# A change to a kernel

A Trainium2 kernel in Tile for eight cores. Each change is traced through the code before it is run; then its result is given, and at the end why.

## The inputs

From the reference program:

~~~python
kernel_name = 'mk_perceiver_d1_seqx_r2_19bc0a'
~~~

The reference program's inputs, by name, type and shape, before any split over the cores:

~~~text
x: bfloat16 [8, 64, 512]
ctx_1024: bfloat16 [8, 1601, 512]
L0_xattn_Wq: bfloat16 [512, 512]
L0_xattn_bq: bfloat16 [512]
L0_xattn_Wk: bfloat16 [512, 512]
L0_xattn_bk: bfloat16 [512]
L0_xattn_Wv: bfloat16 [512, 512]
L0_xattn_bv: bfloat16 [512]
L0_xattn_Wo: bfloat16 [512, 512]
L0_xattn_bo: bfloat16 [512]
L0_attn_W_qkv: bfloat16 [512, 1536]
L0_attn_b_qkv: bfloat16 [1536]
L0_attn_W_out: bfloat16 [512, 512]
L0_attn_b_out: bfloat16 [512]
L0_ffn_w_gate: bfloat16 [1408, 512]
L0_ffn_w_up: bfloat16 [1408, 512]
L0_ffn_w_down: bfloat16 [512, 1408]
~~~

## The kernel

This version passes the check below.

~~~python
import math
import ml_dtypes
import numpy as np
from concourse import bass, mybir
from concourse.libnrt import PhysicalAddress, get_dma_mask_from_physical, logical_to_physical_core_id
BF = mybir.dt.bfloat16
F32 = mybir.dt.float32
F16 = mybir.dt.float16
I16 = mybir.dt.int16
ACT = mybir.ActivationFunctionType
ALU = mybir.AluOpType
AXX = mybir.AxisListType.X
GROUPS = [list(range(8))]
ET = mybir.EngineType
AX = ("core_a", "core_b", "hbm")
D, T, H, I = 512, 64, 16, 1408
IS = I // 8
HALF_I = I // 2
GN = (96, 80)
HBLK = ((128, 128, 128), (128, 128, 64))
EPS = 1e-5
FLOOR = 1e-12
SC = 2.0**14
MAGIC = 1.5 * 2.0**23 * 512.0
BIG = 3.0e38
def input_shard_spec():
    return {
        "x": (AX, None, None),
        "ctx_1024": (AX, None, None),
        "L0_ffn_w_gate": (AX, None),
        "L0_ffn_w_up": (AX, None),
        "L0_ffn_w_down": (AX, None),
    }
def _dft():
    t = np.arange(T)
    r = np.arange(T)
    k = np.where(r <= 32, r, r - 32)
    ang = 2 * np.pi * np.outer(t, k) / T
    cosr = (r <= 32)[None, :]
    f1 = np.where(cosr, np.cos(ang), np.sin(ang)) / T
    f2 = np.where(cosr, np.sin(ang), np.cos(ang)) / T
    f2[:, [0, 32]] = 0.0
    w = np.where((k == 0) | (k == 32), 1.0, 2.0)[:, None]
    cosm = w * np.cos(ang.T) / T
    sinm = w * np.sin(ang.T) / T
    sgn = np.where(r <= 32, 1.0, -1.0)[:, None]
    sinm[[0, 32]] = 0.0
    a = np.concatenate([cosm, -sgn * sinm], 0) / (D // H) * T * T
    b = np.concatenate([cosm, sgn * sinm], 0) * T
    return f1, f2, a, b
def kernel(tc, ins, outs):
    nc = tc.nc
    out = outs[0]
    bf = ml_dtypes.bfloat16
    f1, f2, a_m, b_m = _dft()
    f_np = np.concatenate([f1, f1, f2], 1).astype(np.float16)
    pair = (np.arange(128)[:, None] % 64 == np.arange(128)[None, :] % 64).astype(np.float32)
    half_np = np.zeros((128, 2), np.float32)
    half_np[:64, 0] = 1.0
    half_np[64:, 1] = 1.0
    c32_np = np.concatenate([pair / D, a_m, half_np, T * np.eye(128)[:, :16]], 1).astype(np.float32)
    f_d = nc.inline_tensor(f_np, name="c_f")
    c32_d = nc.inline_tensor(c32_np, name="c_32")
    id_d = nc.inline_tensor(np.eye(128).astype(bf), name="c_id")
    b_d = nc.inline_tensor(b_m.astype(np.float16), name="c_b")
    def wview(ap):
        return ap.rearrange("(c p) n -> p c n", p=128)
    with (
        tc.sbuf_pool(name="sb", bufs=1) as sb,
        tc.psum_pool(name="pb", bufs=3) as pb,
        tc.psum_pool(name="pt", bufs=1) as ptp,
        tc.psum_pool(name="pw", bufs=1) as pwp,
        tc.psum_pool(name="psm", bufs=1) as psm,
        tc.psum_pool(name="pdm", bufs=1) as pdm,
    ):
        _n = [0]
        def S(shape, dt, name):
            return sb.tile(shape, dt, name=name)
        def PB(shape=(128, 512), dt=F32):
            _n[0] += 1
            return pb.tile(list(shape), dt, name=f"pb{_n[0]}", tag="pb")
        sm_bank = [psm.tile([128, 512], F32, name=f"sm{b}") for b in range(2)]
        dm_bank = pdm.tile([128, 512], F32, name="dm_bank")
        _c = [0, 0]
        def PS(p, n, b):
            o = _c[b]
            _c[b] += n
            return sm_bank[b][0:p, o:o + n]
        gath = S([128, 2, 4, 256], BF, "gath")
        wall = [S([128, 8, 8 * GN[gi]], BF, f"wall{gi}") for gi in range(2)]
        wsend = [S([128, 4, 2 * GN[gi]], BF, f"wsend{gi}") for gi in range(2)]
        wdall = S([128, 8, 6 * 128], BF, "wdall")
        wdsend = S([128, 6, 128], BF, "wdsend")
        raw = S([128, 3, 512], BF, "raw")
        rawd = S([128, HALF_I], BF, "rawd")
        eps_t = S([128, 1], F32, "eps_t")
        epf_t = S([128, 1], F32, "epf_t")
        onec = S([128, 1], BF, "onec")
        mx = S([H, 8], F32, "mx")
        scr = S([128, 512], BF, "scr")
        bx = S([128, 5, D], BF, "bx")
        bqkv = S([128, 3 * D], BF, "bqkv")
        row = S([128, 320], BF, "row")
        sdrow = S([128, T], F16, "sdrow")
        warm_t = S([128, D], BF, "warm_t")
        x_t = S([T, D], BF, "x_t")
        ctx_t = S([T, D], BF, "ctx_t")
        f_t = S([T, 192], F16, "f_t")
        c32 = S([128, 128 + 64 + 2 + 16], F32, "c32")
        ident_t = S([128, 128], BF, "ident")
        b_t = S([128, T], F16, "b_t")
        wk_t = S([128, 4, D], BF, "wk_t")
        wq_t = S([128, 4, D], BF, "wq_t")
        wv_t = S([128, 4, D], BF, "wv_t")
        wo_t = S([128, 4, D], BF, "wo_t")
        wqkv_t = S([128, 4, 3 * D], BF, "wqkv_t")
        wout_t = S([128, 4, D], BF, "wout_t")
        bout_b = S([128, 256], BF, "bout_b")
        pairD = c32[:, 0:128]
        a_t = c32[:, 128:192]
        hsel = c32[:, 192:194]
        eye16 = c32[0:16, 194:210]
        ident = ident_t[:]
        e1, e2, ones1 = row[:, 0:128], row[:, 128:256], row[:, 256:320]
        def warm(k, n=512):
            for _ in range(k):
                nc.tensor.matmul(dm_bank[:, 0:n], warm_t[:, 0:128], warm_t[:, 0:n], start=True, stop=True)
        with (
            tc.collective(replica_groups=GROUPS, shared_outs=[gath[:], wall[0][:], wall[1][:], wdall[:]], sems=5) as cc,
            tc.manual_schedule(engines={ET.PE, ET.Activation, ET.DVE, ET.Pool}),
        ):
            sem_gu = cc.sems[0:2]
            sem_d, sem_o = cc.sems[2], cc.sems[3:5]
            g, u, d = ins["L0_ffn_w_gate"], ins["L0_ffn_w_up"], ins["L0_ffn_w_down"]
            nc.sync.dma_start(out=x_t[:], in_=ins["x"][0])
            nc.scalar.dma_start(out=ctx_t[:], in_=ins["ctx_1024"][0, 0:T])
            nc.sync.dma_start(out=wk_t[:], in_=wview(ins["L0_xattn_Wk"][:]))
            wq_v = wview(ins["L0_xattn_Wq"][:])
            nc.sync.dma_start(out=wq_t[:, :, 0:256], in_=wq_v[:, :, 0:256])
            nc.sync.dma_start(out=wq_t[:, :, 256:512], in_=wq_v[:, :, 256:512])
            nc.sync.dma_start(out=c32[:], in_=c32_d[:])
            nc.sync.dma_start(out=raw[0:96, 0, :], in_=g[0:96, :])
            nc.sync.dma_start(out=raw[96:128, 0, :], in_=u[0:32, :])
            nc.sync.dma_start(out=wv_t[:], in_=wview(ins["L0_xattn_Wv"][:]))
            nc.sync.dma_start(out=raw[0:64, 1, :], in_=u[32:96, :])
            nc.sync.dma_start(out=raw[64:128, 1, :], in_=g[96:160, :])
            nc.sync.dma_start(out=wo_t[:], in_=wview(ins["L0_xattn_Wo"][:]))
            nc.sync.dma_start(out=raw[0:16, 2, :], in_=g[160:176, :])
            nc.sync.dma_start(out=raw[16:96, 2, :], in_=u[96:176, :])
            wqkv_v = wview(ins["L0_attn_W_qkv"][:])
            for k in (1, 2, 0):
                nc.sync.dma_start(out=wqkv_t[:, :, k * D:(k + 1) * D], in_=wqkv_v[:, :, k * D:(k + 1) * D])
            for h in range(2):
                nc.sync.dma_start(out=rawd[h * 64:(h + 1) * 64, :], in_=d[:, h * HALF_I:(h + 1) * HALF_I])
            nc.sync.dma_start(out=wout_t[:], in_=wview(ins["L0_attn_W_out"][:]))
            nc.vector.memset(eps_t[:], EPS)
            nc.vector.memset(bx[:, 0:2, :], 0.0)
            nc.vector.memset(warm_t[:], 0.0)
            nc.vector.memset(row[:], 0.0)
            nc.vector.memset(row[0:1, 0:1], 1.0)
            nc.vector.memset(row[0:1, 64:65], 1.0)
            nc.vector.memset(row[0:1, 128:129], 1.0)
            nc.vector.memset(row[0:1, 256:320], 1.0)
            nc.vector.memset(bx[:, 2:5, :], 0.0)
            nc.scalar.activation(scr[:, 0:1], eps_t[:], ACT.Sqrt)
            warm(5)
            nc.gpsimd.dma_start(out=f_t[:], in_=f_d[:])
            for i, nme in ((1, "bk"), (0, "bq"), (2, "bv"), (3, "bo")):
                nc.gpsimd.dma_start(out=bx[0:1, i, :], in_=ins["L0_xattn_" + nme][:].unsqueeze(0))
            nc.gpsimd.dma_start(out=bx[0:1, 4, :], in_=ins["L0_attn_b_out"][:].unsqueeze(0))
            nc.gpsimd.dma_start(out=b_t[:], in_=b_d[:])
            nc.gpsimd.dma_start(out=ident_t[:], in_=id_d[:])
            nc.gpsimd.memset(bqkv[:], 0.0)
            nc.gpsimd.dma_start(out=bqkv[0:1, :], in_=ins["L0_attn_b_qkv"][:].unsqueeze(0))
            nc.gpsimd.memset(wdsend[64:128, 5, :], 0.0)
            nc.gpsimd.memset(gath[:], 0.0)
            class Quant:
                def __init__(self, src, out_bf, nq, nb, tag, p=128, floor=FLOOR * SC, unit=1.0):
                    self.src, self.out, self.floor, self.p, self.unit = src, out_bf, floor, p, unit
                    self.am, self.sc, self.iv = [S([128, nq, nb], F32, v + tag)[0:p] for v in ("am", "sc", "iv")]
                    self.yt = S([128, nq, nb, 16], F16, "y" + tag)
                    self.y = self.yt[0:p]
                    self.shape = [p, nq, nb, 16]
                def bc(self, ap):
                    return ap.unsqueeze(3).to_broadcast(self.shape)
                def reduce(self, b=slice(None)):
                    nc.vector.tensor_reduce(self.am[:, :, b], self.src[:, :, b], AXX, ALU.max, apply_absolute_value=True)
                def f0(self):
                    nc.vector.tensor_scalar(self.sc, self.am, SC / 6.0 / self.unit, self.floor, ALU.mult, ALU.max)
                def f1(self):
                    nc.vector.reciprocal(self.iv, self.sc)
                def factors(self):
                    self.f0()
                    self.f1()
                def scale(self, eng, b=slice(None)):
                    y, src, iv = self.y[:, :, b], self.src[:, :, b], self.bc(self.iv)[:, :, b]
                    if self.unit == 1.0:
                        eng.tensor_tensor(y, src, iv, ALU.mult)
                    else:
                        eng.scalar_tensor_tensor(y, src, 1.0 / self.unit, iv, ALU.mult, ALU.mult)
                def round(self, exact_ties=False, cols=slice(None)):
                    yi = self.yt[0:self.p].rearrange("p q b k -> p (q b k)").bitcast(I16)[:, cols]
                    if exact_ties:
                        nc.vector.tensor_scalar(yi, yi, 255.0, None, ALU.add)
                        nc.vector.tensor_scalar(yi, yi, -512, None, ALU.bitwise_and)
                    else:
                        nc.vector.tensor_scalar(yi, yi, MAGIC, MAGIC, ALU.add, ALU.subtract)
                def rescale(self, eng, b=slice(None)):
                    eng.tensor_tensor(self.out[:, :, b], self.y[:, :, b], self.bc(self.sc)[:, :, b], ALU.mult)
            def v1(ap):
                return ap.rearrange("p (q b k) -> p q b k", q=1, k=16)
            rq_t = S([128, 3, 512], BF, "rq_t")
            WN = (128, 128, 96)
            W = [Quant(v1(raw[0:n, p, :]), v1(rq_t[0:n, p, :]), 1, 32, f"w{p}", p=n) for p, n in enumerate(WN)]
            rd_t = [S([128, 4 * GN[gi]], BF, f"rd{gi}") for gi in range(2)]
            rd_v = rawd[:].rearrange("p (q b k) -> p q b k", q=4, k=16)
            DQ = [
                Quant(rd_v[:, :, gi * 6:gi * 6 + GN[gi] // 16, :], rd_t[gi][:].rearrange("p (q b k) -> p q b k", q=4, k=16),
                      4, GN[gi] // 16, f"d{gi}")
                for gi in range(2)
            ]
            wps = {}
            def wtr(p):
                n = WN[p]
                ps = pwp.tile([128, 4, 128], BF, name=f"ptw{p}", tag="pw")
                for c in range(4):
                    nc.tensor.transpose(ps[:, c, 0:n], rq_t[0:n, p, c * 128:(c + 1) * 128], ident[0:n, 0:n])
                wps[p] = ps
            def wcopy(p, part=0):
                ps = wps[p]
                if p == 0:
                    nc.scalar.copy(wsend[0][:, :, 0:128], ps[:])
                elif p == 1 and part == 0:
                    nc.scalar.copy(wsend[0][:, :, 128:192], ps[:, :, 0:64])
                elif p == 1:
                    nc.scalar.copy(wsend[1][:, :, 0:64], ps[:, :, 64:128])
                else:
                    nc.scalar.copy(wsend[1][:, :, 64:160], ps[:, :, 0:96])
            def wcast(gi):
                inc = cc.remote_dma_broadcast_einops(
                    wall[gi][:], wsend[gi][:].rearrange("p c n -> p (c n)"), remote_sem=sem_gu[gi], repeat="R p f -> S p R f")
                return lambda: cc.wait_inc(sem_gu[gi], inc, acquire=[wall[gi][:]])
            def dtr(gi):
                ps = pwp.tile([128, 3, 128], BF, name=f"ptd{gi}", tag="pw")
                for b, n in enumerate(HBLK[gi]):
                    nc.tensor.transpose(ps[0:n, b, :], rd_t[gi][:, b * 128:b * 128 + n], ident)
                wps[3 + gi] = ps
            def dcopy(gi):
                ps = wps[3 + gi]
                if gi == 0:
                    nc.scalar.copy(wdsend[:, 0:3, :], ps[:])
                else:
                    nc.scalar.copy(wdsend[:, 3:5, :], ps[:, 0:2, :])
                    nc.scalar.copy(wdsend[0:64, 5, :], ps[0:64, 2, :])
            def pqf(ap):
                return ap.rearrange("k (p q f) -> k q p f", p=2, q=2)
            def half_mm(terms, ps=None, start=True, stop=True):
                ps = ps or PB((128, 256))
                for i, (lhs, w) in enumerate(terms):
                    for q in range(2):
                        nc.tensor.matmul(ps[q * 64:(q + 1) * 64, :].rearrange("t (p f) -> t p f", p=2), lhs, pqf(w)[:, q],
                                         start=start and i == 0, stop=stop and i == len(terms) - 1)
                return ps
            st = S([T, 6], F32, "st")
            mv = S([T, 2], F32, "mv")
            rs1 = S([T, 1], F32, "rs1")
            xn1 = S([T, D], F16, "xn1")
            nc.vector.bn_stats(out=st[:], in_=x_t[:])
            nc.vector.bn_aggr(out=mv[:], in_=st[:])
            nc.scalar.activation(rs1[:], mv[:, 1:2], ACT.Sqrt, bias=eps_t[0:T])
            nc.vector.reciprocal(rs1[:], rs1[:])
            nc.vector.tensor_scalar(xn1[:], x_t[:], mv[:, 0:1], rs1[:], ALU.subtract, ALU.mult)
            def dft(src, f, name, copy):
                ps = PB((128, 4, 128))
                for c in range(4):
                    nc.tensor.matmul(ps[:, c, :], src[:, c * 128:(c + 1) * 128], f, start=True, stop=True)
                r = S([128, 4, 128], F16, name)
                copy(r[:], ps[:])
                return r
            def proj(fT, w, e, bias, k0=0, n=D):
                ps = PB((128, n))
                ks = slice(k0, k0 + n)
                for c in range(4):
                    nc.tensor.matmul(ps[:], fT[:, c, :], w[:, c, ks], start=(c == 0), stop=False)
                nc.tensor.matmul(ps[:], e, bias[:, ks], start=False, stop=True)
                return ps
            nc.vector.memset(epf_t[:], EPS * (FLOOR * SC) ** 2)
            nc.vector.memset(onec[:], 1.0)
            nc.vector.memset(sdrow[:], 0.0)
            cF = dft(ctx_t, f_t[:, 64:192], "cF", nc.scalar.copy)
            warm(1)
            nc.scalar.activation(scr[0:T, 0:1], rs1[:], ACT.Exp, scale=0.0)
            xF = dft(xn1, f_t[:, 0:128], "xF", nc.vector.tensor_copy)
            kf_ps = [proj(cF, wk_t, e2, bx[:, 1, :], k * 256, 256) for k in range(2)]
            kf = S([128, D], F32, "kf")
            for k in range(2):
                nc.scalar.copy(kf[:, k * 256:(k + 1) * 256], kf_ps[k][:])
            qf_ps = [proj(xF, wq_t, e1, bx[:, 0, :], k * 256, 256) for k in range(2)]
            pr = S([128, D], F32, "pr")
            gm = S([128, H], F32, "gm")
            for k in range(2):
                ks = slice(k * 256, (k + 1) * 256)
                nc.vector.tensor_tensor(pr[:, ks], qf_ps[k][:], kf[:, ks], ALU.mult)
                nc.vector.tensor_reduce(gm[:, k * 8:(k + 1) * 8], pr[:, ks].rearrange("p (h d) -> p h d", d=32), AXX, ALU.add)
            warm(3)
            corr, corr_e = PS(H, T, 0), PS(H, T, 1)
            for o in (corr, corr_e):
                nc.tensor.matmul(o, gm[:], a_t, start=True, stop=True)
            W[0].reduce()
            bb_ps = PB((128, 256))
            half_mm([(ones1, bx[:, 4, :])], bb_ps)
            nc.scalar.copy(bout_b[:], bb_ps[:])
            x2_ps = ptp.tile([128, 256], F32, name="x2_ps", tag="pt")
            half_mm([(ident[0:T, 0:T], x_t[:]), (ones1, bx[:, 3, :])], x2_ps, stop=False)
            vf_ps = [proj(cF, wv_t, e2, bx[:, 2, :], k * 256, 256) for k in range(2)]
            vf = S([128, D], F16, "vf")
            nc.vector.max(mx[:], corr)
            nmx = S([H, 1], F32, "nmx")
            nc.vector.tensor_scalar(nmx[:], mx[:, 0:1], -1.0, None, ALU.mult)
            nc.vector.memset(mx[:, 4:8], BIG)
            mr = S([H, T], F32, "mr")
            nc.vector.match_replace(mr[:], mx[:], corr, BIG)
            W[0].f0()
            ex = S([H, T], F32, "ex")
            nc.scalar.activation(ex[:], corr_e, ACT.Exp, bias=nmx[:])
            for k in range(2):
                nc.scalar.copy(vf[:, k * 256:(k + 1) * 256], vf_ps[k][:])
            cw = S([H, T], F32, "cw")
            sm = S([H, 1], F32, "sm")
            nc.vector.scalar_tensor_tensor(cw[:], mr[:], BIG, ex[:], ALU.is_ge, ALU.mult, accum_out=sm[:])
            rsm = S([H, 1], F32, "rsm")
            nc.vector.reciprocal(rsm[:], sm[:])
            dg = S([H, H], F32, "dg")
            nc.vector.tensor_scalar(dg[:], eye16, rsm[:], None, ALU.mult)
            W[0].f1()
            W[0].scale(nc.gpsimd)
            cT_ps = PS(T, H, 1)
            nc.tensor.matmul(cT_ps, cw[:], dg[:], start=True, stop=True)
            cT = S([T, H], F16, "cT")
            nc.vector.tensor_copy(cT[:], cT_ps)
            warm(1)
            cf_ps = PS(128, H, 0)
            nc.tensor.matmul(cf_ps, f_t[:, 0:128], cT[:], start=True, stop=True)
            warm(2)
            yf = S([128, D], F16, "yf")
            oT = S([128, 4, T], F16, "oT")
            for k in range(2):
                ks = slice(k * 256, (k + 1) * 256)
                nc.vector.tensor_tensor(
                    yf[:, ks].rearrange("p (h d) -> p h d", d=32), vf[:, ks].rearrange("p (h d) -> p h d", d=32),
                    cf_ps[:, k * 8:(k + 1) * 8].unsqueeze(2).to_broadcast([128, 8, 32]), ALU.mult)
                oT_ps = PB((128, 2, T))
                for c in range(2):
                    kc = 2 * k + c
                    nc.tensor.matmul(oT_ps[:, c, :], yf[:, kc * 128:(kc + 1) * 128], b_t[:], start=True, stop=True)
                nc.scalar.copy(oT[:, 2 * k:2 * k + 2, :], oT_ps[:])
                if k == 0:
                    warm(1)
            nc.scalar.activation(scr[:, 1:2], oT[:, 3, 0:1], ACT.Sqrt, scale=0.0)
            W[0].round(True)
            W[0].rescale(nc.gpsimd)
            W[1].reduce()
            x2 = S([128, 256], F32, "x2")
            s2 = S([128, 2], F32, "s2")
            half_mm([(oT[:, c, :], wo_t[:, c, :]) for c in range(4)], x2_ps, start=False)
            wtr(0)
            wcopy(0)
            nc.vector.tensor_scalar(x2[:], x2_ps[:], 1.0, 0.0, ALU.mult, ALU.add, accum_out=s2[:, 0:1])
            W[1].factors()
            W[1].scale(nc.gpsimd)
            x2b = S([128, 256], F32, "x2b")
            nc.gpsimd.tensor_tensor(x2b[:], x2[:], bout_b[:], ALU.add)
            m2_ps = PS(128, 1, 1)
            nc.tensor.matmul(m2_ps, pairD, s2[:, 0:1], start=True, stop=True)
            xc = S([128, 256], BF, "xc")
            nc.vector.tensor_scalar(xc[:], x2[:], m2_ps, None, ALU.subtract)
            nc.scalar.activation(scr[:, 0:256], xc[:], ACT.Square, accum_out=s2[:, 1:2])
            W[2].reduce(slice(0, 16))
            def transpose2(src, name):
                ps = ptp.tile([128, 2, 128], BF, name="pt_" + name, tag="pt")
                for c in range(2):
                    nc.tensor.transpose(ps[:, c, :], src[:, c * 128:(c + 1) * 128], ident)
                r = S([128, 2, 128], BF, name)
                nc.vector.tensor_copy(r[:], ps[:])
                return lambda kc: r[:, kc // 2, (kc % 2) * 64:(kc % 2 + 1) * 64]
            xcT = transpose2(xc, "xcT")
            vr_ps = PS(128, 66, 0)
            nc.tensor.matmul(vr_ps[0:1, 0:64], s2[:, 1:2], pairD[:, 0:64], start=True, stop=True)
            nc.scalar.activation(sdrow[0:1, :], vr_ps[0:1, 0:64], ACT.Sqrt, bias=eps_t[0:1])
            def qkv_terms(k):
                cols = slice(k * D, (k + 1) * D)
                return [(xcT(c), wqkv_t[:, c, cols]) for c in range(4)] + [(sdrow[:], bqkv[:, cols])]
            k_ps = half_mm(qkv_terms(1))
            W[2].reduce(slice(16, 32))
            W[1].round(True)
            W[1].rescale(nc.gpsimd)
            W[2].factors()
            W[2].scale(nc.gpsimd)
            vt = qkv_terms(2)
            v_ps = half_mm(vt[:2], stop=False)
            nc.tensor.matmul(vr_ps[:, 64:65], pairD, s2[:, 1:2], start=True, stop=True)
            v512 = S([128, 1], F32, "v512")
            nc.vector.tensor_scalar(v512[:], vr_ps[:, 64:65], EPS, float(D), ALU.add, ALU.mult)
            DQ[0].reduce()
            ks = S([128, 1], F32, "ks")
            nc.scalar.activation(scr[:, 0:256], k_ps[:], ACT.Square, accum_out=ks[:])
            k_sb = S([128, 256], F32, "k_sb")
            nc.scalar.copy(k_sb[:], k_ps[:])
            half_mm(vt[2:], v_ps, start=False)
            kn_ps = PS(128, 1, 1)
            nc.tensor.matmul(kn_ps, pairD, ks[:], start=True, stop=True)
            lk = S([128, 1], F32, "lk")
            nc.scalar.activation(lk[:], kn_ps, ACT.Sqrt, scale=v512[:])
            kvp = S([128, 256], BF, "kvp")
            nc.vector.tensor_tensor(kvp[:], v_ps[:], k_sb[:], ALU.mult)
            nc.vector.reciprocal(lk[:], lk[:])
            rk = S([128, 2], BF, "rk")
            nc.vector.tensor_scalar(rk[:], hsel, lk[:], None, ALU.mult)
            DQ[0].factors()
            DQ[1].reduce()
            wtr(1)
            wcopy(1)
            wcopy(1, 1)
            qT_ps = [PB((128, 2, T)) for _ in range(2)]
            for j in range(4):
                js = slice(j * 128, (j + 1) * 128)
                for c in range(4):
                    nc.tensor.matmul(qT_ps[j // 2][:, j % 2, :], wqkv_t[:, c, js], xcT(c), start=(c == 0), stop=False)
                nc.tensor.matmul(qT_ps[j // 2][:, j % 2, :], bqkv[:, js], sdrow[:], start=False, stop=True)
            cast0 = wcast(0)
            DQ[0].scale(nc.gpsimd)
            kvT_ps = PS(128, 4, 0).rearrange("p (c h) -> p c h", c=2)
            for c in range(2):
                nc.tensor.matmul(kvT_ps[:, c, :], kvp[:, c * 128:(c + 1) * 128], rk[:], start=True, stop=True)
            qT = S([128, 4, T], BF, "qT")
            qsq = S([128, 4, T], BF, "qsq")
            oq = S([128, 4, T], BF, "oq")
            for c in range(2):
                cs = slice(2 * c, 2 * c + 2)
                nc.scalar.copy(qT[:, cs], qT_ps[c][:])
                nc.vector.tensor_tensor(
                    oq[:, cs], qT[:, cs], kvT_ps[:, c, :].unsqueeze(2).to_broadcast([128, 2, T]), ALU.mult)
            nc.scalar.activation(qsq[:], qT[:], ACT.Square)
            W[2].round(True)
            W[2].rescale(nc.gpsimd)
            DQ[1].factors()
            DQ[1].scale(nc.gpsimd)
            DQ[0].round(True)
            DQ[0].rescale(nc.gpsimd)
            y_ps = half_mm([(oq[:, c, :], wout_t[:, c, :]) for c in range(4)])
            qn_ps = PS(128, 1, 1)
            for c in range(4):
                for h in range(2):
                    nc.tensor.matmul(qn_ps[h * 64:(h + 1) * 64, :], qsq[:, c, :], onec[:], start=(c == 0), stop=(c == 3))
            rq = S([128, 1], F32, "rq")
            nc.scalar.activation(rq[:], qn_ps, ACT.Sqrt)
            nc.vector.reciprocal(rq[:], rq[:])
            wtr(2)
            wcopy(2)
            cast1 = wcast(1)
            x3 = S([128, 256], F32, "x3")
            s3 = S([128, 2], F32, "s3")
            nc.vector.scalar_tensor_tensor(x3[:], y_ps[:], rq[:], x2b[:], ALU.mult, ALU.add, accum_out=s3[:, 0:1])
            nc.scalar.activation(scr[:, 0:256], x3[:], ACT.Square, accum_out=s3[:, 1:2])
            KF = FLOOR * SC
            m3_ps, e3_ps = PS(128, 1, 0), PS(128, 1, 1)
            warm(1)
            nc.tensor.matmul(m3_ps, pairD, s3[:, 0:1], start=True, stop=True)
            nb3 = S([128, 1], F32, "nb3")
            nc.vector.scalar_tensor_tensor(nb3[:], m3_ps, m3_ps, eps_t[:], ALU.mult, ALU.subtract, reverse1=True)
            d3 = S([128, 256], F32, "d3")
            nc.vector.tensor_scalar(d3[:], x3[:], m3_ps, None, ALU.subtract)
            nc.tensor.matmul(e3_ps, pairD, s3[:, 1:2], start=True, stop=True)
            sd3 = S([128, 1], F32, "sd3")
            nc.scalar.activation(sd3[:], e3_ps, ACT.Sqrt, bias=nb3[:])
            dtr(0)
            dcopy(0)
            nc.scalar.activation(scr[:, 2:3], sd3[:], ACT.Silu, scale=0.0)
            xq = S([128, 256], BF, "xq")
            XQ = Quant(v1(d3[:]), v1(xq[:]), 1, 16, "x", floor=sd3[:], unit=KF)
            XQ.reduce()
            warm(3)
            XQ.factors()
            for k in range(2):
                XQ.scale(nc.vector, slice(k * 8, (k + 1) * 8))
            for k in range(2):
                XQ.round(cols=slice(k * 128, (k + 1) * 128))
            for k in range(2):
                XQ.rescale(nc.vector, slice(k * 8, (k + 1) * 8))
            r3 = S([128, 1], F32, "r3")
            nc.vector.reciprocal(r3[:], sd3[:])
            nc.vector.tensor_scalar(r3[:], r3[:], KF, None, ALU.mult)
            xqT = transpose2(xq, "xqT")
            DQ[1].round(True)
            DQ[1].rescale(nc.gpsimd)
            dtr(1)
            dcopy(1)
            inc_d = cc.remote_dma_broadcast_einops(
                wdall[:], wdsend[:].rearrange("p c n -> p (c n)"), remote_sem=sem_d, repeat="R p f -> S p R f")
            o_w = [w[:].rearrange("p r (c s n) -> p r c s n", c=4, s=2) for w in wall]
            hq = [S([128, 4 * GN[gi]], BF, f"hq{gi}") for gi in range(2)]
            hqT = [S([128, 3, 128], BF, f"hqT{gi}") for gi in range(2)]
            casts = [cast0, cast1]
            gus, HQ, hhs = [], [], []
            for gi in range(2):
                casts[gi]()
                n = GN[gi]
                gu = []
                for k in range(2):
                    ps = PB((128, 4 * n))
                    for c in range(4):
                        for h in range(2):
                            nc.tensor.matmul(ps[h * 64:(h + 1) * 64, :].rearrange("p (r n) -> p r n", r=4), xqT(c),
                                             o_w[gi][:, h * 4:h * 4 + 4, c, k, :], start=(c == 0), stop=(c == 3))
                    gu.append(ps)
                sg = S([128, 4 * n], F32, f"sg{gi}")
                nc.scalar.activation(sg[:], gu[0][:], ACT.Silu, scale=r3[:])
                hh = S([128, 4 * n], F32, f"hh{gi}")
                gus.append((gu[1], sg, hh))
                HQ.append(Quant(v1(hh[:]), v1(hq[gi][:]), 1, n // 4, f"h{gi}"))
            warm(5)
            def hmul(gi):
                up, sg, hh = gus[gi]
                nc.vector.scalar_tensor_tensor(hh[:], up[:], r3[:], sg[:], ALU.mult, ALU.mult)
            for gi in range(2):
                hmul(gi)
                HQ[gi].reduce()
                HQ[gi].factors()
                HQ[gi].scale(nc.vector)
                HQ[gi].round()
                HQ[gi].rescale(nc.vector)
            def htr(gi):
                ps = ptp.tile([128, 3, 128], BF, name=f"pth{gi}", tag="pt")
                pw = pwp.tile([128, 128], BF, name=f"ptg{gi}", tag="pw")
                m = HBLK[gi][2]
                for b in range(2):
                    nc.tensor.transpose(ps[:, b, :], hq[gi][:, b * 128:(b + 1) * 128], ident)
                nc.tensor.transpose(pw[0:m, :], hq[gi][:, 256:256 + m], ident)
                nc.scalar.copy(hqT[gi][:, 0:2, :], ps[:, 0:2, :])
                if gi == 0:
                    nc.scalar.copy(hqT[gi][:, 2, :], pw[:])
                else:
                    nc.vector.tensor_copy(hqT[gi][0:m, 2, :], pw[0:m, :])
            htr(0)
            htr(1)
            cc.wait_inc(sem_d, inc_d, acquire=[wdall[:]])
            wd5 = wdall[:].rearrange("p r (b h n) -> p r b h n", b=6, h=2)
            res = S([128, 2, 128], BF, "res")
            o_ps = [PB((128, 128)) for _ in range(2)]
            def down(gi, p):
                for b in range(3):
                    for hf in range(2):
                        n = HBLK[gi][b]
                        for q in range(2):
                            r0 = p * 4 + q * 2
                            nc.tensor.matmul(
                                o_ps[p][q * 64:(q + 1) * 64, :].rearrange("p (r n) -> p r n", r=2),
                                hqT[gi][0:n, b, hf * 64:(hf + 1) * 64], wd5[0:n, r0:r0 + 2, gi * 3 + b, hf, :],
                                start=(gi + b + hf == 0), stop=(gi == 1 and b == 2 and hf == 1))
            down(0, 0)
            down(0, 1)
            for p in range(2):
                down(1, p)
                nc.vector.tensor_tensor(res[:, p, :], o_ps[p][:], x3[:, p * 128:(p + 1) * 128], ALU.add)
            def phys(lg, arm):
                return PhysicalAddress.from_phys(logical_to_physical_core_id(lg, arm.node_id_4) % 128, node_id=arm.node_id_4)
            for arm in tc.SwitchCoreId([mybir.EngineType.Pool], n=128):
                lg = arm.logical
                me = lg % 8
                dpa = phys(lg - me, arm)
                mask = get_dma_mask_from_physical(arm.pa.phys, dpa.phys)
                for p in range(2):
                    for q in range(2):
                        cc.remote_dma(gath[(me % 2) * 64:(me % 2 + 1) * 64, p, me // 2, q * 128:(q + 1) * 128],
                                      res[q * 64:(q + 1) * 64, p, :], remote_sem=sem_o[p], pid=dpa.pnc,
                                      routing_id=dpa.rid, dma_engine_mask=mask)
                if me == 0:
                    need = 2 * sum(
                        bin(get_dma_mask_from_physical(phys(lg + s, arm).phys, dpa.phys)).count("1") for s in range(8))
                    for p in range(2):
                        cc.wait_inc(sem_o[p], need, acquire=[gath[:, p, :, :]])
            ov = out.rearrange("(b i) t (p f) -> p i t b f", i=2, p=2)
            for p in range(2):
                nc.sync.dma_start(out=ov[p], in_=gath[:, p])
~~~

## The check

Each version is built for the chip and then run in the instruction-level simulator with its race detector on. The run must end, and the outputs must be finite and agree with the reference within bounds. A version can fail by a data race, a semaphore race, a deadlock, NaN or inf, wrong values, a read of memory that it has not written, or a refusal by the build. The simulator fills memory that was never written with NaN and refuses most reads of bytes that still belong to an earlier tile. Tile gives a tile its slot at its first write; tiles of one tag take their slots in the order in which the code first writes them, while other ready work may be reordered; a deadlock over slots is found when the kernel is built.

## Change 1, to the kernel above

~~~diff
--- before.py
+++ after.py
@@ -133,8 +133,11 @@
             sem_d, sem_o = cc.sems[2], cc.sems[3:5]
             g, u, d = ins["L0_ffn_w_gate"], ins["L0_ffn_w_up"], ins["L0_ffn_w_down"]
             nc.sync.dma_start(out=x_t[:], in_=ins["x"][0])
-            nc.scalar.dma_start(out=ctx_t[:], in_=ins["ctx_1024"][0, 0:T])
-            nc.sync.dma_start(out=wk_t[:], in_=wview(ins["L0_xattn_Wk"][:]))
+            wk_v = wview(ins["L0_xattn_Wk"][:])
+            nc.sync.dma_start(out=wk_t[:, :, 0:256], in_=wk_v[:, :, 0:256])
+            nc.sync.dma_start(out=ctx_t[:], in_=ins["ctx_1024"][0, 0:T])
+            nc.sync.dma_start(out=f_t[:], in_=f_d[:])
+            nc.sync.dma_start(out=wk_t[:, :, 256:512], in_=wk_v[:, :, 256:512])
             wq_v = wview(ins["L0_xattn_Wq"][:])
             nc.sync.dma_start(out=wq_t[:, :, 0:256], in_=wq_v[:, :, 0:256])
             nc.sync.dma_start(out=wq_t[:, :, 256:512], in_=wq_v[:, :, 256:512])
@@ -149,9 +152,10 @@
             nc.sync.dma_start(out=raw[16:96, 2, :], in_=u[96:176, :])
             wqkv_v = wview(ins["L0_attn_W_qkv"][:])
             for k in (1, 2, 0):
+                if k == 0:
+                    for h in range(2):
+                        nc.sync.dma_start(out=rawd[h * 64:(h + 1) * 64, :], in_=d[:, h * HALF_I:(h + 1) * HALF_I])
                 nc.sync.dma_start(out=wqkv_t[:, :, k * D:(k + 1) * D], in_=wqkv_v[:, :, k * D:(k + 1) * D])
-            for h in range(2):
-                nc.sync.dma_start(out=rawd[h * 64:(h + 1) * 64, :], in_=d[:, h * HALF_I:(h + 1) * HALF_I])
             nc.sync.dma_start(out=wout_t[:], in_=wview(ins["L0_attn_W_out"][:]))
             nc.vector.memset(eps_t[:], EPS)
             nc.vector.memset(bx[:, 0:2, :], 0.0)
@@ -164,7 +168,6 @@
             nc.vector.memset(bx[:, 2:5, :], 0.0)
             nc.scalar.activation(scr[:, 0:1], eps_t[:], ACT.Sqrt)
             warm(5)
-            nc.gpsimd.dma_start(out=f_t[:], in_=f_d[:])
             for i, nme in ((1, "bk"), (0, "bq"), (2, "bv"), (3, "bo")):
                 nc.gpsimd.dma_start(out=bx[0:1, i, :], in_=ins["L0_xattn_" + nme][:].unsqueeze(0))
             nc.gpsimd.dma_start(out=bx[0:1, 4, :], in_=ins["L0_attn_b_out"][:].unsqueeze(0))
@@ -277,13 +280,14 @@
                 r = S([128, 4, 128], F16, name)
                 copy(r[:], ps[:])
                 return r
-            def proj(fT, w, e, bias, k0=0, n=D):
-                ps = PB((128, n))
-                ks = slice(k0, k0 + n)
-                for c in range(4):
-                    nc.tensor.matmul(ps[:], fT[:, c, :], w[:, c, ks], start=(c == 0), stop=False)
-                nc.tensor.matmul(ps[:], e, bias[:, ks], start=False, stop=True)
-                return ps
+            def proj(fT, w, e, bias):
+                pss = [PB((128, 256)) for _ in range(2)]
+                for k, ps in enumerate(pss):
+                    for c in range(4):
+                        nc.tensor.matmul(ps[:], fT[:, c, :], w[:, c, k * 256:(k + 1) * 256], start=(c == 0), stop=False)
+                for k, ps in enumerate(pss):
+                    nc.tensor.matmul(ps[:], e, bias[:, k * 256:(k + 1) * 256], start=False, stop=True)
+                return pss
             nc.vector.memset(epf_t[:], EPS * (FLOOR * SC) ** 2)
             nc.vector.memset(onec[:], 1.0)
             nc.vector.memset(sdrow[:], 0.0)
@@ -291,11 +295,11 @@
             warm(1)
             nc.scalar.activation(scr[0:T, 0:1], rs1[:], ACT.Exp, scale=0.0)
             xF = dft(xn1, f_t[:, 0:128], "xF", nc.vector.tensor_copy)
-            kf_ps = [proj(cF, wk_t, e2, bx[:, 1, :], k * 256, 256) for k in range(2)]
+            kf_ps = proj(cF, wk_t, e2, bx[:, 1, :])
             kf = S([128, D], F32, "kf")
             for k in range(2):
                 nc.scalar.copy(kf[:, k * 256:(k + 1) * 256], kf_ps[k][:])
-            qf_ps = [proj(xF, wq_t, e1, bx[:, 0, :], k * 256, 256) for k in range(2)]
+            qf_ps = proj(xF, wq_t, e1, bx[:, 0, :])
             pr = S([128, D], F32, "pr")
             gm = S([128, H], F32, "gm")
             for k in range(2):
@@ -312,7 +316,7 @@
             nc.scalar.copy(bout_b[:], bb_ps[:])
             x2_ps = ptp.tile([128, 256], F32, name="x2_ps", tag="pt")
             half_mm([(ident[0:T, 0:T], x_t[:]), (ones1, bx[:, 3, :])], x2_ps, stop=False)
-            vf_ps = [proj(cF, wv_t, e2, bx[:, 2, :], k * 256, 256) for k in range(2)]
+            vf_ps = proj(cF, wv_t, e2, bx[:, 2, :])
             vf = S([128, D], F16, "vf")
             nc.vector.max(mx[:], corr)
             nmx = S([H, 1], F32, "nmx")
@@ -363,8 +367,6 @@
             x2 = S([128, 256], F32, "x2")
             s2 = S([128, 2], F32, "s2")
             half_mm([(oT[:, c, :], wo_t[:, c, :]) for c in range(4)], x2_ps, start=False)
-            wtr(0)
-            wcopy(0)
             nc.vector.tensor_scalar(x2[:], x2_ps[:], 1.0, 0.0, ALU.mult, ALU.add, accum_out=s2[:, 0:1])
             W[1].factors()
             W[1].scale(nc.gpsimd)
@@ -372,6 +374,8 @@
             nc.gpsimd.tensor_tensor(x2b[:], x2[:], bout_b[:], ALU.add)
             m2_ps = PS(128, 1, 1)
             nc.tensor.matmul(m2_ps, pairD, s2[:, 0:1], start=True, stop=True)
+            wtr(0)
+            wcopy(0)
             xc = S([128, 256], BF, "xc")
             nc.vector.tensor_scalar(xc[:], x2[:], m2_ps, None, ALU.subtract)
             nc.scalar.activation(scr[:, 0:256], xc[:], ACT.Square, accum_out=s2[:, 1:2])
@@ -417,12 +421,10 @@
             rk = S([128, 2], BF, "rk")
             nc.vector.tensor_scalar(rk[:], hsel, lk[:], None, ALU.mult)
             DQ[0].factors()
-            DQ[1].reduce()
-            wtr(1)
-            wcopy(1)
-            wcopy(1, 1)
             qT_ps = [PB((128, 2, T)) for _ in range(2)]
             for j in range(4):
+                if j == 2:
+                    wtr(1)
                 js = slice(j * 128, (j + 1) * 128)
                 for c in range(4):
                     nc.tensor.matmul(qT_ps[j // 2][:, j % 2, :], wqkv_t[:, c, js], xcT(c), start=(c == 0), stop=False)
@@ -438,22 +440,22 @@
             for c in range(2):
                 cs = slice(2 * c, 2 * c + 2)
                 nc.scalar.copy(qT[:, cs], qT_ps[c][:])
+                if c == 0:
+                    wcopy(1)
                 nc.vector.tensor_tensor(
                     oq[:, cs], qT[:, cs], kvT_ps[:, c, :].unsqueeze(2).to_broadcast([128, 2, T]), ALU.mult)
             nc.scalar.activation(qsq[:], qT[:], ACT.Square)
             W[2].round(True)
             W[2].rescale(nc.gpsimd)
-            DQ[1].factors()
-            DQ[1].scale(nc.gpsimd)
-            DQ[0].round(True)
-            DQ[0].rescale(nc.gpsimd)
-            y_ps = half_mm([(oq[:, c, :], wout_t[:, c, :]) for c in range(4)])
+            y_ps = half_mm([(oq[:, c, :], wout_t[:, c, :]) for c in range(2)], stop=False)
             qn_ps = PS(128, 1, 1)
             for c in range(4):
                 for h in range(2):
                     nc.tensor.matmul(qn_ps[h * 64:(h + 1) * 64, :], qsq[:, c, :], onec[:], start=(c == 0), stop=(c == 3))
+            half_mm([(oq[:, c, :], wout_t[:, c, :]) for c in range(2, 4)], y_ps, start=False)
             rq = S([128, 1], F32, "rq")
             nc.scalar.activation(rq[:], qn_ps, ACT.Sqrt)
+            wcopy(1, 1)
             nc.vector.reciprocal(rq[:], rq[:])
             wtr(2)
             wcopy(2)
@@ -462,6 +464,7 @@
             s3 = S([128, 2], F32, "s3")
             nc.vector.scalar_tensor_tensor(x3[:], y_ps[:], rq[:], x2b[:], ALU.mult, ALU.add, accum_out=s3[:, 0:1])
             nc.scalar.activation(scr[:, 0:256], x3[:], ACT.Square, accum_out=s3[:, 1:2])
+            DQ[1].reduce()
             KF = FLOOR * SC
             m3_ps, e3_ps = PS(128, 1, 0), PS(128, 1, 1)
             warm(1)
@@ -473,13 +476,15 @@
             nc.tensor.matmul(e3_ps, pairD, s3[:, 1:2], start=True, stop=True)
             sd3 = S([128, 1], F32, "sd3")
             nc.scalar.activation(sd3[:], e3_ps, ACT.Sqrt, bias=nb3[:])
-            dtr(0)
-            dcopy(0)
             nc.scalar.activation(scr[:, 2:3], sd3[:], ACT.Silu, scale=0.0)
             xq = S([128, 256], BF, "xq")
             XQ = Quant(v1(d3[:]), v1(xq[:]), 1, 16, "x", floor=sd3[:], unit=KF)
             XQ.reduce()
             warm(3)
+            DQ[1].factors()
+            DQ[1].scale(nc.gpsimd)
+            DQ[0].round(True)
+            DQ[0].rescale(nc.gpsimd)
             XQ.factors()
             for k in range(2):
                 XQ.scale(nc.vector, slice(k * 8, (k + 1) * 8))
@@ -493,6 +498,8 @@
             xqT = transpose2(xq, "xqT")
             DQ[1].round(True)
             DQ[1].rescale(nc.gpsimd)
+            dtr(0)
+            dcopy(0)
             dtr(1)
             dcopy(1)
             inc_d = cc.remote_dma_broadcast_einops(
~~~

### Trace

1. Hunks in order.
 - Loads: `ctx_t` and `f_t` move to `nc.sync`, and `wk_t` splits into columns 0:256 and 256:512.
 - `rawd` loads move ahead of the k=0 part of `wqkv_t`.
 - The Pool load of `f_t` is removed.
 - `proj` now takes two `pb` tiles and issues both bias matmuls last; its three callers change.
 - `wtr(0)`/`wcopy(0)` move after the `m2_ps` matmul (tag `pw`, `wsend[0]`).
 - `DQ[1].reduce()` leaves its old place, `wtr(1)` enters the qT loop at j=2, and both `wcopy(1…)` calls leave.
 - `wcopy(1)` goes after the first `qT` copy. `DQ[1]` factors/scale and `DQ[0]` round/rescale leave. `y_ps` splits around `qn_ps`. `wcopy(1, 1)` goes after the `rq` Sqrt.
 - `DQ[1].reduce()` returns after the x3 Square.
 - `dtr(0)`/`dcopy(0)` leave, and the four DQ calls return after `warm(3)`.
 - `dtr(0)`/`dcopy(0)` return before `dtr(1)`.

2. Loads. The columns 0:256 and 256:512 cover all 512 of `wk_t`. `f_t` is still loaded whole before its first reader, `dft(ctx_t, f_t[:, 64:192], ...)`. The `rawd` rows 0:64 and 64:128 are still both loaded inside the k=0 trip, before `DQ[0].reduce()`. The Trainium skill says DMAs do not complete in issue order; Tile's tracked dependences on each tile supply the waits. These loads close.

3. `proj` and tag `pb`, three slots. First writes run cF (slot 0), xF (1), kf0 (2), kf1 (0, after the Activation copy of cF), qf0 (1, after the DVE copy of xF), qf1 (2, after the copy of kf0). Does kf1's wait for a slot block kf0's bias matmul, which now sits behind it on PE? kf1 needs only cF's copy, which stands earlier on Activation, so no. qf1 needs kf0's copy, and kf0's bias matmul precedes all qf matmuls on PE. bb follows with kf1's slot, then vf0 and vf1 take those of qf0 and qf1, whose DVE multiplies wait for no later PE work. No cycle.

4. Accumulation in `proj`. Two groups are open at once. Do they share a bank? The Trainium skill states that a first matmul clears the written bits of its whole bank on the quadrants written. PSUM tiles are padded to a bank, so k=0 and k=1 are in different banks; the bias matmul has start=False and adds to bits set by its own group. Closed.

5. `wtr(0)`/`wcopy(0)` moved. `rq_t[.,0]` is rescaled on Pool well before. PE issues the transposes after `m2_ps`, and `wcopy(0)` writes `wsend[0][:, :, 0:128]` from the `pw` bank. Activation then does the xc Square. The `xc` subtract on DVE needs only `m2_ps`. Nothing circular arises.

6. `wtr(1)` at j=2. The `pw` slot needs ptw0's copy, done at `wcopy(0)`. It reads `rq_t[.,1]`, rescaled on Pool after `W[1].round(True)`, both earlier. The interruption of the qT accumulation falls between j=1 and j=2, into another bank, so no group is broken. Closed.

7. `wcopy(1)` and the cast. Sequence in the resulting code:
 - `wtr(1)` inside the qT loop;
 - after the loop, unchanged, `cast0 = wcast(0)`;
 - `DQ[0].scale(nc.gpsimd)`, the kvT matmuls;
 - in `for c in range(2)`, trip c=0: `nc.scalar.copy(qT[:, cs], ...)`, then `wcopy(1)`.
 `wcast(0)` sends `wsend[gi][:].rearrange("p c n -> p (c n)")`: all 4 × 192 columns. Who has written them by then? `GN[0]`=96, so the tile is [128, 4, 192]. `wcopy(0)` wrote n=0:128. The columns 128:192 come only from `nc.scalar.copy(wsend[0][:, :, 128:192], ps[:, :, 0:64])`, p=1 part 0, which now follows in the code.

8. Could the later write still be ordered before the send? The dependence comes from the traced order: the cast is traced as a reader before this write, so the write must wait for the read, not the reverse. Does any other line fill 128:192? The memsets cover `bx`, `warm_t`, `row`, `bqkv`, `wdsend[64:128, 5, :]`, `gath`, `sdrow` and small tiles, never `wsend`. `S` draws from a pool with one buffer per name, so no earlier contents exist. `wcast` creates the transfer when called; the returned lambda holds only the wait. So the send reads 128 × 4 × 64 bf16 elements that nothing has written. They are up-projection rows 32:96, so the receiver's `wall[0]` would carry the fill into `o_w[0]` with k=1 and from there into `gu`.

9. `wcopy(1, 1)` and `wcast(1)`. `wsend[1]` columns 0:64 are written after the `rq` Sqrt and 64:160 in `wcopy(2)`, both before `cast1 = wcast(1)`. `wtr(2)` needs the `pw` slot freed by `wcopy(1, 1)`; that copy waits for `qn_ps`, which is ahead of `wtr(2)` on PE. Sound.

10. `y_ps` split. The first call has start on c=0 and no stop; the second has start=False and stops at c=3. `qn_ps` lies in `sm_bank[1]`, a separate bank, so its start flags leave y's bits alone. `qsq` comes after both qT copies and needs nothing from the second half. Sound.

11. DQ moves. `DQ[1].reduce` precedes its factors and scale. `DQ[0].scale` (Pool) precedes `round` and `rescale`, which precede `dtr(0)`. `dcopy(0)` precedes ptd1's first write, and both dcopies precede the `wdall` cast. Sound. The order of PS calls is unchanged, so bank columns stay as they were.

12. Weighing. The slot and accumulation changes close. The fault at steps 7 and 8 is certain on every schedule, because the reader is traced ahead of the only writer of columns 128:192. With NaN fill, the same bytes would also spread NaN through `gu`; the root and the first event is the unwritten read by the cast. The forecast is failure at that read, with NaN as the nearest alternative label.

Verdict before the run: it reads memory that it has not written, or goes out of bounds (chance of passing: 3 in 100).

### Result

The version read memory that it had not written, or went out of bounds.

~~~text
concourse.bass_interp.WorkerFailure: Worker process crashed during simulation: 3 (exit code 1), 7 (exit code 1)
Worker 3 raised RuntimeError: Attempt to read data for sbuf tensor wsend0_118 (id: 9) accessed memory that's partially uninitialized
(The other workers' errors are in this exception's `raised`, and on stderr.)
~~~

## Trying a fix

Steps 7 and 8 hold. The partially uninitialized `wsend0_118` that Worker 3 reports is `wsend[0]`, whose columns 128:192 are unwritten at `wcast(0)`. The send must be traced after `wcopy(1)`; moving the send keeps the copy where the change put it. `wsend[1]` and `wdsend` are complete before their sends.

~~~diff
--- before.py
+++ after.py
@@ -430,5 +430,4 @@
                     nc.tensor.matmul(qT_ps[j // 2][:, j % 2, :], wqkv_t[:, c, js], xcT(c), start=(c == 0), stop=False)
                 nc.tensor.matmul(qT_ps[j // 2][:, j % 2, :], bqkv[:, js], sdrow[:], start=False, stop=True)
-            cast0 = wcast(0)
             DQ[0].scale(nc.gpsimd)
             kvT_ps = PS(128, 4, 0).rearrange("p (c h) -> p c h", c=2)
@@ -443,4 +442,5 @@
                 if c == 0:
                     wcopy(1)
+                    cast0 = wcast(0)
                 nc.vector.tensor_tensor(
                     oq[:, cs], qT[:, cs], kvT_ps[:, c, :].unsqueeze(2).to_broadcast([128, 2, T]), ALU.mult)
~~~

Both writers of `wsend[0]`, `wcopy(0)` for columns 0:128 and `wcopy(1)` for 128:192, now precede the send, which therefore waits for them. The new risk is a cycle through Pool, but `wcopy(1)` needs only `wtr(1)` and the first `qT_ps`, whose Pool inputs come earlier. `W[2].rescale` still follows the send. Counts and space are unchanged; a second fault hidden by the crash remains possible but looks unlikely. Chance of passing: 92 in 100.

The patched version passed the check.

The run confirms that tracing the send behind `wcopy(1)` cures the unwritten read; the patched version was not run on a chip. The copy keeps its place in the loop `for c in range(2)` that copies `qT_ps` to `qT`. Given up is the chance to send ahead of that loop, and on Pool the send now follows `DQ[0].scale(nc.gpsimd)`. The other place to mend is `wcopy(1)` itself, put back before the send, which would undo that part of the change.

## Why change 1 failed

Tile takes dependences from the order of the code: a write traced after a read waits for it, and a read never waits for a write traced later. The rule comes from the code and the run. Before the change both parts of `wcopy(1)` stood ahead of `wcast(0)`, so the send waited for its data. A chip would be harmed: every receiver would get stale bytes as up-projection weights (not run).

The trace in hindsight. The forecast was right, in its label and in its low chance of passing. Steps 7 and 8 decided it and hold: the columns, their one writer, and the send ahead of it. The patched version keeps the new `proj`, the `wtr(1)` placement, the `y_ps` split and the DQ moves, so its pass settles in the simulator the doubts of steps 3, 4, 6, 9, 10 and 11. Steps 7 and 8 rested on no left-out line.

To carry over. When a write that fills part of a buffer moves, or a read of that buffer such as a send, check that each range the read covers still has its writer earlier in the code than the call that issues the read.
